# A change to a kernel

A Trainium2 kernel in Tile for eight cores. Each change is traced through the code before it is run; then its result is given, and at the end why.

## The inputs

From the reference program:

~~~python
kernel_name = 'mk_recurrent_d1_jaxref_r4_57a778'
~~~

The reference program's inputs, by name, type and shape, before any split over the cores:

~~~text
L0_attn_x: bfloat16 [16, 512, 256]
L0_attn_ln0_w: bfloat16 [256]
L0_attn_ln0_b: bfloat16 [256]
L0_attn_ln1_w: bfloat16 [256]
L0_attn_ln1_b: bfloat16 [256]
L0_attn_ln2_w: bfloat16 [256]
L0_attn_ln2_b: bfloat16 [256]
L0_attn_time_decay: bfloat16 [256]
L0_attn_time_first: bfloat16 [256]
L0_attn_tmk: bfloat16 [256]
L0_attn_tmv: bfloat16 [256]
L0_attn_tmr: bfloat16 [256]
L0_attn_Wk: bfloat16 [256, 256]
L0_attn_Wv: bfloat16 [256, 256]
L0_attn_Wr: bfloat16 [256, 256]
L0_attn_Wo: bfloat16 [256, 256]
L0_attn_cmk: bfloat16 [256]
L0_attn_cmr: bfloat16 [256]
L0_attn_Wfk: bfloat16 [1024, 256]
L0_attn_Wfr: bfloat16 [256, 256]
L0_attn_Wfv: bfloat16 [256, 1024]
L0_ffn_Wg: bfloat16 [256, 8]
L0_ffn_W1: bfloat16 [8, 256, 512]
L0_ffn_W2: bfloat16 [8, 512, 256]
~~~

## The kernel

This version passes the check below.

~~~python
import concourse.bass as bass
import concourse.tile as tile
from concourse import mybir
from concourse.masks import make_identity
from concourse.kernels.custom_comms.mesh import tile_mesh_allgather_device, tile_mesh_alltoall_device
F32 = mybir.dt.float32
BF = mybir.dt.bfloat16
I32 = mybir.dt.int32
A = mybir.AluOpType
ACT = mybir.ActivationFunctionType
AX = mybir.AxisListType
ET = mybir.EngineType
GROUPS = [list(range(8))]
EPS = 1e-5
CAP = 192
HC = CAP // 2
PENALTY = 5.0
BONUS = 8.0
VA = ["ln1_w", "ln1_b", "tmk", "tmv", "tmr", "time_decay", "time_first"]
VB = ["ln2_w", "ln2_b", "cmk", "cmr"]
class Op:
    __slots__ = ("eng", "deps", "users", "tab", "lat", "rank", "tens", "npend", "ready", "hot", "tail", "fin", "path")
class Ten:
    def __init__(self, make, cls=None):
        self.make, self.cls, self.t, self.left, self.live = make, cls, None, 0, False
    def __call__(self):
        if self.t is None:
            self.t = self.make()
        return self.t
    def __getitem__(self, k):
        return self()[k]
class Plan:
    HOP = {"P": 0.2, "A": 0.2, "D": 0.12, "G": 0.15, "S": 0.0}
    def __init__(self, slots):
        self.ops, self.wr, self.rd, self.slots = [], {}, {}, slots
        self.hot, self.bonus = False, 0.0
    def op(self, eng, cost=None, fn=None, r=(), w=(), lat=0.0, tab=None, tail=0.0, at=None):
        o = Op()
        o.eng = eng if isinstance(eng, dict) else {eng: (cost, fn)}
        o.tab, o.lat, o.tail, o.ready, o.users = tab, lat, tail, at or 0.0, []
        deps = {}
        for k in r:
            for q in self.wr.get(k, ()):
                deps[q] = None
        for k in w:
            for q in self.rd.get(k, ()):
                deps[q] = None
            if k in r:
                self.wr[k] = []
                self.rd[k] = []
        for k in r:
            if k not in w:
                self.rd.setdefault(k, []).append(o)
        for k in w:
            self.wr.setdefault(k, []).append(o)
        deps.pop(o, None)
        o.deps = list(deps)
        for q in o.deps:
            q.users.append(o)
        o.tens = []
        for k in list(r) + list(w):
            if isinstance(k, Ten) and k.cls and k not in o.tens:
                o.tens.append(k)
                k.left += 1
        o.hot, o.fin, o.rank = self.hot, None, self.bonus
        self.ops.append(o)
        return o
    def issue(self, penalty, tab0):
        ops = self.ops
        for o in reversed(ops):
            c = min(v[0] for v in o.eng.values())
            o.path = o.tail + c + o.lat + max((u.path for u in o.users), default=0.0) + 0.1
            o.rank += o.path
            o.npend = len(o.deps)
        free = {k: 0.0 for k in "PADGS"}
        cur, t = tab0, 0.0
        pend = [o for o in ops if o.npend == 0]
        slots = dict(self.slots)
        done, events, order = 0, [], []
        import heapq
        n = 0
        hots = [o for o in ops if o.hot]
        def est(h, depth):
            a = max(h.ready, t)
            for q in h.deps:
                if q.fin is None:
                    if depth > 2:
                        return 1e9
                    f = est(q, depth + 1) + min(v[0] for v in q.eng.values())
                else:
                    f = q.fin
                a = max(a, f + q.lat + 0.15)
            return a
        while done < len(ops):
            progress = True
            while progress:
                progress = False
                for e in "PADGS":
                    if free[e] > t + 1e-9:
                        continue
                    best, bs = None, -1e9
                    soon = min([est(h, 0) for h in hots if h.fin is None and e in h.eng] + [1e9])
                    for o in pend:
                        if e not in o.eng or o.ready > t + 1e-9:
                            continue
                        need = {}
                        for x in o.tens:
                            if not x.live:
                                need[x.cls] = need.get(x.cls, 0) + 1
                        if any(slots[c] < k for c, k in need.items()):
                            continue
                        c = o.eng[e][0]
                        if not o.hot and soon < t + c - 0.2:
                            continue
                        if len(o.eng) > 1:
                            other = [k for k in o.eng if k != e][0]
                            q = sum(p.eng[other][0] for p in pend if other in p.eng and p.rank > o.rank and p.ready <= t + 1e-9)
                            if max(free[other] - t, 0.0) + q + o.eng[other][0] < c:
                                continue
                        s = o.rank
                        if e == "A" and o.tab and o.tab != cur:
                            s -= penalty
                        if s > bs:
                            best, bs = o, s
                    if best is None:
                        continue
                    o = best
                    pend.remove(o)
                    c, fn = o.eng[e]
                    for x in o.tens:
                        if not x.live:
                            x.live = True
                            slots[x.cls] -= 1
                    if e == "A" and o.tab and o.tab != cur:
                        cur = o.tab
                        order.append(("tab", cur))
                        c += 1.3
                    free[e] = t + c
                    o.fin = t + c
                    heapq.heappush(events, (t + c, n, e, o))
                    n += 1
                    order.append((t, e, fn))
                    progress = True
            future = [o.ready for o in pend if o.ready > t + 1e-9]
            nt = min([events[0][0]] if events else [1e9])
            nt = min([nt] + future)
            assert nt < 1e8, "stuck"
            t = nt
            while events and events[0][0] <= t + 1e-9:
                _, _, e, o = heapq.heappop(events)
                done += 1
                for x in o.tens:
                    x.left -= 1
                    if x.left == 0:
                        slots[x.cls] += 1
                for u in o.users:
                    u.npend -= 1
                    hop = self.HOP[e] if (len(u.eng) > 1 or e not in u.eng) else 0.06
                    u.ready = max(u.ready, t + o.lat + hop)
                    if u.npend == 0:
                        pend.append(u)
        return order
def input_shard_spec():
    return {"L0_attn_x": (("core_a", "core_b", "hbm"), None, None)}
def kernel(tc: tile.TileContext, ins: dict, outs: list) -> None:
    nc = tc.nc
    T, S = nc.tensor, nc.scalar
    V, G = nc.vector, nc.gpsimd
    out = outs[0]
    x_d = ins["L0_attn_x"][:].flatten_outer_dims()
    zbuf = nc.dram_tensor("zslots", [8 * CAP, 256], BF)
    ybuf = nc.dram_tensor("yslots", [8 * CAP, 256], BF)
    with tc.tile_pool(name="cst", bufs=1) as cst, tc.tile_pool(name="big", bufs=1) as big, \
            tc.tile_pool(name="wk", bufs=2) as wk, tc.tile_pool(name="sm", bufs=1) as sm, \
            tc.tile_pool(name="ps", bufs=2, space=bass.MemoryType.PSUM) as ps, \
            tc.tile_pool(name="pm", bufs=3, space=bass.MemoryType.PSUM) as pm, tc.tile_pool(name="po_", bufs=2, space=bass.MemoryType.PSUM) as po_, \
            tc.tile_pool(name="pq", bufs=1, space=bass.MemoryType.PSUM) as pq:
        S.preload_act_table_set("natural_log_exp_and_others")
        x_sb = big.tile([128, 8, 256], BF, name="x_sb")
        xv = x_d.rearrange("(i p) c -> p i c", p=128)
        nc.sync.dma_start(out=x_sb[:, 0:4, :], in_=xv[:, 0:4, :])
        nc.sync.dma_start(out=x_sb[:, 4:8, :], in_=xv[:, 4:8, :])
        ident = cst.tile([128, 128], BF, name="ident")
        make_identity(nc, ident[:])
        wg = cst.tile([128, 2, 8], BF, name="wg")
        vrA = cst.tile([14, 128], BF, name="vrA")
        vrB = cst.tile([8, 128], BF, name="vrB")
        for i, n in enumerate(VA[:4]):
            nc.scalar.dma_start(out=vrA[2 * i:2 * i + 2, :], in_=ins["L0_attn_" + n][:].rearrange("(h p) -> h p", p=128))
        nc.sync.dma_start(out=wg[:], in_=ins["L0_ffn_Wg"][:].rearrange("(h p) e -> p h e", p=128))
        l0 = cst.tile([128, 512], BF, name="l0")
        for i, n in enumerate(VA[4:]):
            nc.sync.dma_start(out=vrA[8 + 2 * i:10 + 2 * i, :], in_=ins["L0_attn_" + n][:].rearrange("(h p) -> h p", p=128))
        nc.sync.dma_start(out=l0[:, 0:256], in_=ins["L0_attn_ln0_w"][:].rearrange("(o c) -> o c", o=1).broadcast_to([128, 256]))
        nc.sync.dma_start(out=l0[:, 256:512], in_=ins["L0_attn_ln0_b"][:].rearrange("(o c) -> o c", o=1).broadcast_to([128, 256]))
        nat = {}
        late = []
        for n in ["Wk", "Wv", "Wr", "Wo", "Wfr"]:
            nat[n] = cst.tile([128, 2, 256], BF, name="nat" + n)
            d_ = nc.sync.dma_start(out=nat[n][:], in_=ins["L0_attn_" + n][:].rearrange("(h p) c -> p h c", p=128))
            if n in ("Wo", "Wfr"):
                late.append(d_)
        natfk = big.tile([128, 8, 256], BF, name="zs")
        late.append(nc.sync.dma_start(out=natfk[:], in_=ins["L0_attn_Wfk"][:].rearrange("(h p) c -> p h c", p=128)))
        natfv = big.tile([128, 2, 1024], BF, name="ys")
        late.append(nc.sync.dma_start(out=natfv[:], in_=ins["L0_attn_Wfv"][:].rearrange("(h p) c -> p h c", p=128)))
        zero = cst.tile([128, 256], BF, name="zero")
        V.memset(zero[:], 0.0)
        late.append(nc.sync.dma_start(out=zbuf[:].rearrange("(p i) c -> p i c", p=128), in_=zero[:].unsqueeze(1).broadcast_to([128, 8 * CAP // 128, 256])))
        w1 = cst.tile([128, 16, 512], BF, name="w1")
        w2 = cst.tile([128, 32, 256], BF, name="w2")
        ones_bf = cst.tile([128, 128], BF, name="ones_bf")
        V.memset(ones_bf[:], 1.0)
        c40 = cst.tile([128, 1], F32, name="c40")
        V.memset(c40[:], 40.0)
        mhalf = cst.tile([128, 8], F32, name="mhalf")
        V.memset(mhalf[:], -0.5)
        exps = cst.tile([128, 8], F32, name="exps")
        for j in range(8):
            V.memset(exps[:, j:j + 1], 2.0 ** (-28 + 4 * j) if j < 7 else 4.0)
        steps = cst.tile([128, 10], F32, name="steps")
        for r_ in range(10):
            V.memset(steps[:, r_:r_ + 1], 8.0 ** -r_)
        idf = cst.tile([128, 128], F32, name="idf")
        make_identity(nc, idf[:])
        iot = cst.tile([128, 8], F32, name="iot")
        G.iota(iot[:], [[1, 8]], base=0, channel_multiplier=0, allow_small_or_imprecise_dtypes=True)
        gm = cst.tile([128, 8], F32, name="gm")
        G.memset(gm[:], 1.0)
        G.affine_select(gm[:], gm[:], [[-16, 8]], A.is_ge, 0.0, base=0, channel_multiplier=1)
        G.affine_select(gm[:], gm[:], [[16, 8]], A.is_ge, 0.0, base=15, channel_multiplier=-1)
        for i, n in enumerate(VB):
            G.dma_start(out=vrB[2 * i:2 * i + 2, :], in_=ins["L0_attn_" + n][:].rearrange("(h p) -> h p", p=128))
        srep = big.tile([128, 8, 8, 16], F32, name="kf1")
        G.tensor_copy(srep[:], idf[:].rearrange("p (j s) -> p s j", s=8).unsqueeze(2).broadcast_to([128, 8, 8, 16]))
        hT = big.tile([128, 2, 2, 514], BF, name="hTa")
        G.memset(hT[:, :, :, 0:2], 0.0)
        h2T = big.tile([128, 2, 2, 514], BF, name="hTb")
        G.memset(h2T[:, :, :, 0:2], 0.0)
        utri = cst.tile([128, 128], BF, name="utri")
        G.memset(utri[:], 1.0)
        G.affine_select(utri[:], utri[:], [[1, 128]], A.is_gt, 0.0, base=0, channel_multiplier=-1)
        hotp = cst.tile([128, 8, 18], BF, name="hotp")
        G.memset(hotp[:], 0.0)
        hot = hotp[:, :, 9:17]
        y = big.tile([128, 8, 256], BF, name="y")
        pps, aas, bbs = [], [], []
        for k in range(2):
            pps.append(cst.tile([128, 513], F32, name="pp%d" % k))
            aas.append(cst.tile([128, 514], BF, name="aa%d" % k))
            bbs.append(cst.tile([128, 514], BF, name="bb%d" % k))
            G.memset(pps[k][:, 0:1], -1e38)
            G.memset(aas[k][:, 0:1], 0.0)
            G.memset(bbs[k][:, 0:1], 0.0)
        B3 = [128, 8, 8]
        pl = Plan({"tp": 2, "mm": 3, "po": 2, "sr": 1, "t1": 1, "t2": 1, "hn": 2, "vsb": 2, "rc": 2, "H": 2, "mxx": 2, "mnn": 2, "ea": 2, "eb": 2, "er": 2, "Bv": 2, "den": 2, "num": 2, "gl": 2, "t": 2})
        op = pl.op
        def small(shape, name, dt=F32):
            return cst.tile(shape, dt, name=name)
        def ten(pool, shape, dt, name):
            return Ten(lambda: pool.tile(shape, dt, name=name), name)
        def arrive(key, at):
            op("S", 0.0, lambda: None, w=[key], at=at)
        for k_, at in (("x0", 3.2), ("x1", 4.5), ("wg", 5.0), ("vrA", 7.0), ("l0", 7.5), ("Wk", 8.3), ("Wv", 8.7), ("Wr", 9.1), ("vrB", 9.0),
                       ("const", 6.0), ("Wo", 16.0), ("Wfr", 16.5), ("Wfk", 18.0), ("Wfv", 20.0), ("w1", 30.0), ("w2", 36.0)):
            arrive(k_, at)
        mean, var, r, r0 = [small([128, 8], n) for n in ("mean", "var", "r", "r0")]
        pl.hot = True
        xT = big.tile([128, 2, 1024], BF, name="xT")
        def tposes(pt, src, n, off):
            for i in range(n):
                T.transpose(pt[:, off + i * 128:off + (i + 1) * 128], src(i), ident[:])
        for ch in range(2):
            pt = ten(ps, [128, 1024], BF, "tp")
            for hx in range(2):
                op("P", 0.43, lambda pt=pt, ch=ch, hx=hx: tposes(pt, lambda i: x_sb[:, 4 * hx + i, ch * 128:(ch + 1) * 128], 4, hx * 512), r=["x%d" % hx], w=[pt])
            op("A", 0.9, lambda pt=pt, ch=ch: S.copy(xT[:, ch, :], pt[:]), r=[pt], w=["xT"])
        def stats(src, lo_, n, mean_, var_, key, res, tag):
            st = small([128, n, 6], "st" + tag)
            for i in range(n):
                op("D", 0.335, lambda i=i: V.bn_stats(st[:, i, :], src[:, lo_ + i, :]), r=[key(i)], w=[(tag, "st")])
            me, mo = st[:, :, 1], st[:, :, 4]
            t = small([128, n], "stt" + tag)
            def f1():
                V.tensor_tensor(t[:], me, mo, A.subtract)
                V.tensor_tensor(var_, st[:, :, 2], st[:, :, 5], A.add)
                V.tensor_tensor(mean_, me, mo, A.add)
                V.tensor_tensor(t[:], t[:], t[:], A.mult)
                V.tensor_scalar(var_, var_, 1.0 / 256.0, EPS, A.mult, A.add)
                V.tensor_scalar(mean_, mean_, 0.5, None, A.mult)
                V.scalar_tensor_tensor(var_, t[:], 0.25, var_, A.mult, A.add)
            op("D", 0.6, f1, r=[(tag, "st")], w=res)
        stats(x_sb, 0, 8, mean[:], var[:], lambda i: "x%d" % (i // 4), ["mean", "var"], "x")
        def rsq_ops(dst, v, kin, kout, tag):
            op("A", 0.1, lambda: S.activation(dst, v, ACT.Ln), r=[kin], w=[(tag, "ln")], tab="exp")
            op("A", 0.1, lambda: S.activation(dst, dst, ACT.Exp, scale=-0.5), r=[(tag, "ln")], w=[kout], tab="exp")
        rsq_ops(r[:], var[:], "var", "r", "rx")
        plg = ten(po_, [128, 9, 8], F32, "po")
        def f():
            for ch in range(2):
                T.matmul(plg[:, 8, :], ones_bf[:], wg[:, ch, :], start=ch == 0, stop=ch == 1)
        op("P", 0.1, f, r=["wg"], w=[plg])
        def f():
            for i in range(8):
                for ch in range(2):
                    T.matmul(plg[:, i, :], xT[:, ch, i * 128:(i + 1) * 128], wg[:, ch, :], start=ch == 0, stop=ch == 1)
        op("P", 0.5, f, r=["wg", "xT"], w=[plg])
        cs, v2, mx, se, nmr = [small([128, 8], n) for n in ("cs", "v2", "mx", "se", "nmr")]
        lg = small(B3, "lg")
        pe = small([128, 8, 8], "pe")
        op("D", 0.08, lambda: V.tensor_copy(cs[:], plg[:, 8, :]), r=[plg], w=["cs"])
        op("D", 0.14, lambda: V.tensor_tensor(lg[:], mean[:].unsqueeze(2).broadcast_to(B3), cs[:].unsqueeze(1).broadcast_to(B3), A.mult), r=["mean", "cs"], w=["lg"])
        op("D", 0.14, lambda: V.tensor_tensor(lg[:], plg[:, 0:8, :], lg[:], A.subtract), r=[plg, "lg"], w=["lg"])
        op("D", 0.14, lambda: V.tensor_tensor(lg[:], lg[:], r[:].unsqueeze(2).broadcast_to(B3), A.mult), r=["lg", "r"], w=["lg"])
        op("D", 0.14, lambda: V.reduce_max(mx[:], lg[:], AX.X), r=["lg"], w=["mx"])
        op("D", 0.14, lambda: V.tensor_tensor(lg[:], lg[:], mx[:].unsqueeze(2).broadcast_to(B3), A.subtract), r=["lg", "mx"], w=["lg"])
        op("A", 0.15, lambda: S.activation(lg[:], lg[:], ACT.Exp), r=["lg"], w=["lg"], tab="exp")
        op("D", 0.14, lambda: V.reduce_sum(se[:], lg[:], AX.X), r=["lg"], w=["se"])
        op("D", 0.12, lambda: V.reciprocal(se[:], se[:]), r=["se"], w=["se"])
        op("D", 0.14, lambda: V.tensor_tensor(pe[:].rearrange("p e i -> p i e"), lg[:], se[:].unsqueeze(2).broadcast_to(B3), A.mult), r=["lg", "se"], w=["pe"])
        vals = small([128, 8, 8], "vals")
        op("G", 0.1, lambda: tile_mesh_alltoall_device(tc, vals[:], pe[:], replica_groups=GROUPS), r=["pe"], w=["vals"], lat=1.3)
        pl.hot = False
        def f():
            V.tensor_scalar(v2[:], var[:], -EPS, None, A.add)
            V.tensor_tensor(v2[:], v2[:], r[:], A.mult)
            V.tensor_tensor(v2[:], v2[:], r[:], A.mult)
            V.tensor_scalar(v2[:], v2[:], EPS, None, A.add)
        op("D", 0.5, f, r=["var", "r"], w=["v2"])
        rsq_ops(r0[:], v2[:], "v2", "r0a", "r0x")
        op("D", 0.08, lambda: V.tensor_tensor(r0[:], r0[:], r[:], A.mult), r=["r0a", "r"], w=["r0"])
        op("D", 0.08, lambda: V.scalar_tensor_tensor(nmr[:], mean[:], -1.0, r[:], A.mult, A.mult), r=["mean", "r"], w=["nmr"])
        vc, om = small([128, 22], "vc"), small([128, 22], "om")
        for key, vr_, lo_, n in (("vA", vrA, 0, 14), ("vB", vrB, 14, 8)):
            pv = ten(po_, [128, n], BF, "po")
            op("P", 0.1, lambda pv=pv, vr_=vr_, n=n: T.transpose(pv[:], vr_[:], ident[0:n, 0:n]), r=["vr" + key[1]], w=[pv])
            op("D", 0.1, lambda pv=pv, lo_=lo_, n=n: V.tensor_copy(vc[:, lo_:lo_ + n], pv[:]), r=[pv], w=[key])
            op("D", 0.1, lambda lo_=lo_, n=n: V.tensor_scalar(om[:, lo_:lo_ + n], vc[:, lo_:lo_ + n], -1.0, 1.0, A.mult, A.add), r=[key], w=["o" + key])
        col = {n: [vc[:, 2 * i + h:2 * i + h + 1] for h in range(2)] for i, n in enumerate(VA + VB)}
        ocol = {n: [om[:, 2 * i + h:2 * i + h + 1] for h in range(2)] for i, n in enumerate(VA + VB)}
        dec = small([128, 4], "dec")
        op("A", 0.1, lambda: S.activation(dec[:, 0:2], vc[:, 10:12], ACT.Exp), r=["vA"], w=["dec0"], tab="exp")
        op("D", 0.08, lambda: V.tensor_scalar(dec[:, 2:4], dec[:, 0:2], -1.0, None, A.mult), r=["dec0"], w=["dec"])
        wcol = [dec[:, 2 + h:3 + h] for h in range(2)]
        ucol = col["time_first"]
        ebase, iod, t8, t8b = [small([128, 8], n) for n in ("ebase", "iod", "t8", "t8b")]
        gidx, thr0 = small([128, 1], "gidx"), small([128, 1], "thr0")
        def f():
            V.tensor_scalar(t8[:], iot[:], 1.0, None, A.add)
            V.tensor_tensor(t8b[:], exps[:], gm[:], A.mult)
            V.tensor_tensor(t8[:], t8[:], gm[:], A.mult)
            V.reduce_sum(thr0[:], t8b[:], AX.X)
            V.reduce_sum(gidx[:], t8[:], AX.X)
            V.tensor_scalar(ebase[:], iot[:], float(CAP), None, A.mult)
            V.tensor_scalar(iod[:], iot[:], -1.0, 8.0, A.mult, A.add)
        op("D", 0.7, f, r=["const"], w=["const2"])
        z = big.tile([128, 8, 256], BF, name="z")
        x0 = big.tile([128, 8, 256], BF, name="x0")
        def ln_T(src, b, wn, bn, dst, keyin, keyout, tag, pool_rsq):
            m, v, rr = [small([128, 4], n + tag) for n in ("m1", "v1", "r1")]
            stats(src, 4 * b, 4, m[:], v[:], lambda i: (keyin, b, i // 2), [(tag, "m"), (tag, "v")], tag)
            if pool_rsq:
                op("G", 1.0, lambda: G.tensor_tensor(rr[:], v[:], mhalf[:, 0:4], A.pow), r=[(tag, "v")], w=[(tag, "r")])
            else:
                rsq_ops(rr[:], v[:], (tag, "v"), (tag, "r"), tag + "q")
            h = ten(wk, [128, 4, 256], BF, "hn")
            for i in range(4):
                op("D", 0.256, lambda i=i: V.tensor_scalar(h[:, i, :], src[:, 4 * b + i, :], m[:, i:i + 1], rr[:, i:i + 1], A.subtract, A.mult), r=[(tag, "m"), (tag, "r"), (keyin, b, i // 2)], w=[h])
            pt = ten(ps, [128, 2, 512], BF, "tp")
            for ch in range(2):
                def f(ch=ch):
                    for i in range(4):
                        T.transpose(pt[:, ch, i * 128:(i + 1) * 128], h[:, i, ch * 128:(ch + 1) * 128], ident[:])
                op("P", 0.35, f, r=[h], w=[pt])
                op("A", 0.66, lambda ch=ch: S.activation(dst[:, ch, b, 2:514], pt[:, ch, :], ACT.Identity, bias=col[bn][ch], scale=col[wn][ch]), r=[pt, "vB" if wn == "ln2_w" else "vA"], w=[(keyout, b, ch), (keyout, b)])
        for b in range(2):
            zz = ten(wk, [128, 4, 256], BF, "hn")
            for i in range(4):
                ti = 4 * b + i
                op("D", 0.256, lambda zz=zz, i=i, ti=ti: V.tensor_scalar(zz[:, i, :], x_sb[:, ti, :], mean[:, ti:ti + 1], r0[:, ti:ti + 1], A.subtract, A.mult), r=["mean", "r0"], w=[zz])
            for hx in range(2):
                op("D", 0.335, lambda zz=zz, hx=hx: V.tensor_tensor(zz[:, 2 * hx:2 * hx + 2], zz[:, 2 * hx:2 * hx + 2], l0[:, 0:256].unsqueeze(1).broadcast_to([128, 2, 256]), A.mult), r=[zz, "l0"], w=[("zz", b, hx), zz])
                def addb(E, zz=zz, hx=hx, b=b):
                    E.tensor_tensor(x0[:, 4 * b + 2 * hx:4 * b + 2 * hx + 2, :], zz[:, 2 * hx:2 * hx + 2], l0[:, 256:512].unsqueeze(1).broadcast_to([128, 2, 256]), A.add)
                op({"D": (0.335, lambda f=addb: f(V)), "G": (1.1, lambda f=addb: f(G))}, r=[("zz", b, hx), "l0", zz], w=[("x0", b, hx)])
            ln_T(x0, b, "ln1_w", "ln1_b", hT, "x0", "hT", "a%d" % b, False)
        for i in range(8):
            op("A", 0.45, lambda i=i: S.activation(z[:, i, :], x_sb[:, i, :], ACT.Identity, bias=nmr[:, i:i + 1], scale=r[:, i:i + 1]), r=["nmr", "r"], w=["z"])
        def wTp(n):
            pt = ten(ps, [128, 2, 256], BF, "tp")
            def f():
                for ch in range(2):
                    for oh in range(2):
                        T.transpose(pt[:, ch, oh * 128:(oh + 1) * 128], nat[n][:, oh, ch * 128:(ch + 1) * 128], ident[:])
            op("P", 0.4, f, r=[n], w=[pt])
            return pt
        def wT(n, mixer, vk):
            pt = wTp(n)
            res = cst.tile([128, 2, 2, 256], BF, name="T" + n)
            for ch in range(2):
                for k, c_ in ((0, col), (1, ocol)):
                    op({"A": (0.36, lambda k=k, ch=ch, c_=c_: S.mul(res[:, k, ch, :], pt[:, ch, :], c_[mixer][ch])),
                        "D": (0.4, lambda k=k, ch=ch, c_=c_: V.tensor_scalar(res[:, k, ch, :], pt[:, ch, :], c_[mixer][ch], None, A.mult))}, r=[pt, vk, "o" + vk], w=["T" + n])
            return res
        def anycopy(dst, src, ca, cd, r, w, tail=0.0):
            op({"A": (ca, lambda: S.copy(dst(), src())), "D": (cd, lambda: V.tensor_copy(dst(), src()))}, r=r, w=w, tail=tail)
        WkT, WvT, WrT = wT("Wk", "tmk", "vA"), wT("Wv", "tmv", "vA"), wT("Wr", "tmr", "vA")
        WoT = cst.tile([128, 2, 256], BF, name="TWo")
        pto = wTp("Wo")
        anycopy(lambda: WoT[:], lambda: pto[:], 0.48, 0.6, [pto], ["TWo"])
        WfrT = wT("Wfr", "cmr", "vB")
        WfkT = cst.tile([128, 2, 1024], BF, name="TWfk")
        WfvT = cst.tile([128, 8, 256], BF, name="TWfv")
        for ch in range(2):
            pt = ten(ps, [128, 1024], BF, "tp")
            def f(pt=pt, ch=ch):
                for hb in range(8):
                    T.transpose(pt[:, hb * 128:(hb + 1) * 128], natfk[:, hb, ch * 128:(ch + 1) * 128], ident[:])
            op("P", 0.7, f, r=["Wfk"], w=[pt])
            op("A", 0.9, lambda pt=pt, ch=ch: S.copy(WfkT[:, ch, :], pt[:]), r=[pt], w=["TWfk"])
        for k in range(2):
            pt = ten(ps, [128, 4, 256], BF, "tp")
            def f(pt=pt, k=k):
                for hb in range(4):
                    for ch in range(2):
                        T.transpose(pt[:, hb, ch * 128:(ch + 1) * 128], natfv[:, ch, (4 * k + hb) * 128:(4 * k + hb + 1) * 128], ident[:])
            op("P", 0.7, f, r=["Wfv"], w=[pt])
            op("A", 0.9, lambda pt=pt, k=k: S.mul(WfvT[:, 4 * k:4 * k + 4, :], pt[:], 0.5), r=[pt], w=["TWfv"])
        pl.hot = True
        pr_ = ten(pq, [128, 8, 64], F32, "sr")
        def f():
            for s_ in range(8):
                rep_ = T.matmul(pr_[:, s_, :], srep[:, s_].rearrange("p g j -> p (g j)"), vals[:].rearrange("p r i -> p (r i)"), start=True, stop=True)
            for d_ in late:
                tc.add_manual_dep(d_.ins, rep_.ins.name, mybir.DependencyInfo(mybir.DependencyClass.Sync, mybir.DependencyReason.DATA), reason="the exchange goes ahead of these loads")
        for w_, src in ((w1, ins["L0_ffn_W1"][:].rearrange("e (h p) f -> p (e h) f", p=128)), (w2, ins["L0_ffn_W2"][:].rearrange("e (h p) d -> p (e h) d", p=128))):
            k_ = w_.shape[1] // 2
            for q in range(2):
                late.append(nc.sync.dma_start(out=w_[:, q * k_:(q + 1) * k_, :], in_=src[:, q * k_:(q + 1) * k_, :]))
        op("P", 1.3, f, r=["vals", "const"], w=[pr_])
        vr = small([128, 512], "vr")
        anycopy(lambda: vr[:], lambda: pr_[:].rearrange("p s f -> p (s f)"), 0.48, 0.6, [pr_], ["vr"])
        junk = sm.tile([128, 512], BF, name="junk")
        thr, lo, scl, nb = [small([128, 1], n) for n in ("thr", "lo", "scl", "nb")]
        t7 = small([128, 7], "t7")
        stp, gst = small([128, 10], "stp"), small([128, 10], "gst")
        def count(thr_, key, rnd):
            c, n, g = small([128, 1], "cnt%d" % (rnd % 2)), small([128, 1], "ngt%d" % (rnd % 2)), small([128, 7], "ge%d" % (rnd % 2))
            op("D", 0.663, lambda: V.tensor_scalar(junk[:], vr[:], thr_, 0.0, A.is_ge, A.add, accum_out=c[:]), r=["vr", key], w=[("c", rnd)])
            pc = ten(pq, [128, 8], F32, "sr")
            op("P", 0.35, lambda: T.matmul(pc[:], c[:].broadcast_to([128, 128]), gm[:], start=True, stop=True), r=[("c", rnd)], w=[pc])
            op("D", 0.08, lambda: V.tensor_scalar(g[:], pc[:, 0:7], 1024.0, 0.0, A.is_ge, A.add, accum_out=n[:]), r=[pc], w=[("n", rnd)])
            return g, n
        g0, n0 = count(thr0[:], "const2", 99)
        op("D", 0.08, lambda: V.tensor_tensor(t7[:], g0[:], exps[:, 0:7], A.mult), r=[("n", 99)], w=["t7"])
        op("D", 0.08, lambda: V.reduce_max(lo[:], t7[:], AX.X), r=["t7"], w=[("lo", 0)])
        op("D", 0.07, lambda: V.tensor_scalar(scl[:], lo[:], 2.0 ** -28, 2.0, A.max, A.mult), r=[("lo", 0)], w=["scl"])
        op("D", 0.13, lambda: V.tensor_scalar(stp[:], steps[:], scl[:], None, A.mult), r=["scl"], w=["stp"])
        op("D", 0.13, lambda: V.tensor_scalar(gst[:], stp[:], gidx[:], None, A.mult), r=["stp", "const2"], w=["gst"])
        op("D", 0.07, lambda: V.tensor_tensor(thr[:], lo[:], gst[:, 0:1], A.add), r=[("lo", 0), "gst"], w=[("thr", 0)])
        for rnd in range(9):
            g_, n_ = count(thr[:], ("thr", rnd), rnd)
            if rnd < 8:
                op("D", 0.07, lambda rnd=rnd: V.tensor_tensor(nb[:], lo[:], gst[:, rnd + 1:rnd + 2], A.add), r=[("lo", rnd), "gst", ("thr", rnd)], w=[("nb", rnd)])
                op("D", 0.13, lambda rnd=rnd, n_=n_: V.scalar_tensor_tensor(thr[:], n_[:], stp[:, rnd:rnd + 1], nb[:], A.mult, A.add), r=[("n", rnd), ("nb", rnd)], w=[("thr", rnd + 1)])
            op("D", 0.13, lambda rnd=rnd, n_=n_: V.scalar_tensor_tensor(lo[:], n_[:], stp[:, rnd:rnd + 1], lo[:], A.mult, A.add), r=[("n", rnd), ("lo", rnd)] + ([("nb", rnd)] if rnd < 8 else []), w=[("lo", rnd + 1)])
        thrs = small([128, 8, 1], "thrs")
        op("G", 0.1, lambda: tile_mesh_allgather_device(tc, thrs[:], lo[:], "R p f -> S p R f", replica_groups=GROUPS), r=[("lo", 9)], w=["thrs"], lat=1.6)
        sel, key, q3, ov = [small(B3, n) for n in ("sel", "key", "q3", "ov")]
        kmx, gw, smx, hg, slf = [small([128, 8], n) for n in ("kmx", "gw", "smx", "hg", "slf")]
        def chain(fns, first, lastk):
            prev = first
            for i, (c, fn) in enumerate(fns):
                nxt = [lastk] if i == len(fns) - 1 else [(lastk, i)]
                op("D", c, fn, r=prev, w=nxt)
                prev = nxt
        chain([
            (0.14, lambda: V.tensor_tensor(sel[:], pe[:], thrs[:].rearrange("p e f -> p (e f)").unsqueeze(2).broadcast_to(B3), A.is_ge)),
            (0.14, lambda: V.tensor_tensor(key[:], pe[:], sel[:], A.mult)),
            (0.14, lambda: V.scalar_tensor_tensor(key[:], sel[:], -1.0, key[:], A.add, A.add)),
            (0.14, lambda: V.reduce_max(kmx[:], key[:].rearrange("p e i -> p i e"), AX.X)),
            (0.08, lambda: V.tensor_scalar(kmx[:], kmx[:], 0.0, -2.0, A.is_ge, A.mult)),
            (0.14, lambda: V.tensor_tensor(q3[:], pe[:], kmx[:].unsqueeze(1).broadcast_to(B3), A.add)),
            (0.14, lambda: V.tensor_tensor(key[:], key[:], q3[:], A.max)),
            (0.14, lambda: V.reduce_max(gw[:], key[:].rearrange("p e i -> p i e"), AX.X)),
            (0.14, lambda: V.tensor_tensor(sel[:], key[:], gw[:].unsqueeze(1).broadcast_to(B3), A.is_equal)),
            (0.14, lambda: V.tensor_tensor(sel[:], sel[:], iod[:].unsqueeze(2).broadcast_to(B3), A.mult)),
            (0.14, lambda: V.reduce_max(smx[:], sel[:].rearrange("p e i -> p i e"), AX.X)),
            (0.14, lambda: V.tensor_tensor(hot, sel[:], smx[:].unsqueeze(1).broadcast_to(B3), A.is_equal)),
        ], ["thrs", "pe", "const2"], "hot")
        op("D", 0.08, lambda: V.tensor_scalar(hg[:], gw[:], 0.5, None, A.mult), r=["hot"], w=["hg"])
        prk_ = ten(pq, [128, 8, 9], F32, "sr")
        def f():
            T.matmul(prk_[:], utri[:], hotp[:, :, 9:18], start=True, stop=False)
            for d in range(1, 9):
                T.matmul(prk_[:], ones_bf[:], hotp[:, :, 9 - d:18 - d], start=False, stop=d == 8)
        op("P", 0.9, f, r=["hot"], w=[prk_])
        rk = small([128, 8, 9], "rk")
        slot, mxi, mxf = small([128, 8], "slot", I32), small([128, 1], "mxi", I32), small([128, 1], "mxf")
        op("D", 0.14, lambda: V.tensor_copy(rk[:], prk_[:]), r=[prk_], w=["rk"])
        chain([
            (0.11, lambda: V.tensor_scalar(ov[:], rk[:, :, 0:8], float(CAP), 8192.0, A.is_ge, A.mult)),
            (0.14, lambda: V.tensor_tensor(ov[:], ov[:], rk[:, :, 0:8], A.add)),
            (0.14, lambda: V.tensor_tensor(ov[:], ov[:], ebase[:].unsqueeze(2).broadcast_to(B3), A.add)),
            (0.14, lambda: V.tensor_tensor(ov[:], ov[:], hot, A.mult)),
            (0.14, lambda: V.reduce_sum(slf[:], ov[:].rearrange("p e i -> p i e"), AX.X)),
            (0.08, lambda: V.tensor_copy(slot[:], slf[:])),
        ], ["rk"], "slot")
        op("D", 0.08, lambda: V.reduce_max(mxf[:], rk[:, :, 8], AX.X), r=["rk"], w=["mxf"])
        op("D", 0.08, lambda: V.tensor_copy(mxi[:], mxf[:]), r=["mxf"], w=["mxi"])
        pl.hot = False
        last = G.to_reg(8 * CAP - 1)
        spc = small([128, 8], "spc")
        for i in range(8):
            def f(i=i):
                G.memset(spc[:, i:i + 1], 0.0)
                d_ = G.indirect_dma_start(zbuf[:], bass.IndirectOffsetOnAxis(slot[:, i:i + 1], 0), z[:, i, :], None, bounds_check=last, oob_is_err=False)
                if i:
                    tc.declare_no_dep(d_.ins, group="scatter", reason="slots are distinct")
                tc.add_to_no_dep_group("scatter", d_.ins)
            op("G", 0.99, f, r=["slot", "z"], w=["zbuf"], lat=2.0)
        rw = big.tile([128, 2, 1024], BF, name="rw")
        x1 = x0
        xk2 = big.tile([128, 2, 2, 512], BF, name="xk2")
        kfs = [big.tile([128, 8, 512], BF, name="kf%d" % b) for b in range(2)]
        def proj(W, nW, b, oh, after=()):
            pk = ten(pm, [128, 512], F32, "mm")
            def f():
                n = 0
                for which in range(2):
                    for ch in range(2):
                        T.matmul(pk[:], W[:, which, ch, oh * 128:(oh + 1) * 128], hT[:, ch, b, 2 - which:514 - which], start=n == 0, stop=n == 3)
                        n += 1
            op("P", 1.2, f, r=[nW, ("hT", b)] + list(after), w=[pk])
            return pk
        def tt(out_, a, b_, alu, r, w, both=True):
            d = {"D": (0.335, lambda: V.tensor_tensor(out_(), a(), b_(), alu))}
            if both:
                d["G"] = (1.11, lambda: G.tensor_tensor(out_(), a(), b_(), alu))
            op(d, r=r, w=w)
        def wkv(g):
            b, oh = g // 2, g % 2
            pk = proj(WkT, "TWk", b, oh, [("ppd", g - 1)] if g else [])
            pp, aa, bb = pps[g % 2], aas[g % 2], bbs[g % 2]
            kp, ka, kb = ("pp", g % 2), ("aa", g % 2), ("bb", g % 2)
            op("D", 1.12, lambda: V.tensor_tensor_scan(pp[:, 1:513], wcol[oh].broadcast_to([128, 512]), pk[:], -1e38, A.add, A.max), r=["dec", pk], w=[kp, ("ppd", g)])
            H = ten(wk, [128, 512], BF, "H")
            op("D", 0.6, lambda: V.tensor_tensor(H[:], pk[:], pp[:, 0:512], A.subtract), r=[kp, pk, ("ppd", g)], w=[H])
            mxx, mnn = ten(wk, [128, 2, 512], BF, "mxx"), ten(wk, [128, 2, 512], BF, "mnn")
            for dst, alu in ((mnn, A.min), (mxx, A.max)):
                op("D", 0.263, lambda dst=dst, alu=alu: V.tensor_scalar(dst[:, 0, :], H[:], wcol[oh], 0.0, A.subtract, alu), r=[H, "dec"], w=[dst])
                op("D", 0.263, lambda dst=dst, alu=alu: V.tensor_scalar(dst[:, 1, :], H[:], ucol[oh], 0.0, A.add, alu), r=[H, "vA"], w=[dst])
            ea, eb = ten(wk, [128, 2, 512], BF, "ea"), ten(wk, [128, 2, 512], BF, "eb")
            op("A", 0.95, lambda: S.activation(eb[:], mnn[:], ACT.Exp), r=[mnn], w=[eb], tab="exp")
            op("A", 0.95, lambda: S.activation(ea[:], mxx[:], ACT.Exp, scale=-1.0), r=[mxx], w=[ea], tab="exp")
            pv, pr = proj(WvT, "TWv", b, oh, [("ppd", g)]), proj(WrT, "TWr", b, oh, [("ppd", g)])
            vsb = ten(wk, [128, 512], BF, "vsb")
            op("A", 0.48, lambda: S.copy(vsb[:], pv[:]), r=[pv], w=[vsb])
            rc = ten(wk, [128, 512], F32, "rc")
            er = ten(wk, [128, 512], BF, "er")
            op("A", 0.57, lambda: S.activation(rc[:], pr[:], ACT.Relu, bias=c40[:]), r=[pr], w=[rc])
            op("A", 0.61, lambda: S.activation(er[:], rc[:], ACT.Exp, scale=-1.0, bias=c40[:]), r=[rc], w=[er], tab="exp")
            op("G", 0.58, lambda: G.tensor_scalar(er[:], er[:], 1.0, 1.0, A.add, A.mult), r=[er], w=[er])
            Bv = ten(wk, [128, 2, 512], BF, "Bv")
            tt(lambda: Bv[:, 0, :], lambda: eb[:, 0, :], lambda: vsb[:], A.mult, [eb, vsb], [("bv", g, 0), Bv])
            tt(lambda: Bv[:, 1, :], lambda: eb[:, 1, :], lambda: vsb[:], A.mult, [eb, vsb], [("bv", g, 1), Bv])
            op("D", 1.12, lambda: V.tensor_tensor_scan(bb[:, 1:513], ea[:, 0, :], eb[:, 0, :], 0.0, A.mult, A.add), r=[ea, eb], w=[kb, ("bbd", g)])
            den, num = ten(wk, [128, 512], BF, "den"), ten(wk, [128, 512], BF, "num")
            tt(lambda: den[:], lambda: bb[:, 0:512], lambda: ea[:, 1, :], A.mult, [kb, ("bbd", g), ea], [den])
            tt(lambda: den[:], lambda: den[:], lambda: eb[:, 1, :], A.add, [den, eb], [den])
            tt(lambda: den[:], lambda: den[:], lambda: er[:], A.mult, [den, er], [den])
            ld = ten(wk, [128, 512], F32, "rc")
            op("A", 0.52, lambda: S.activation(ld[:], den[:], ACT.Ln), r=[den], w=[ld], tab="exp")
            op("A", 0.52, lambda: S.activation(den[:], ld[:], ACT.Exp, scale=-1.0), r=[ld, den], w=[den], tab="exp")
            op("D", 1.12, lambda: V.tensor_tensor_scan(aa[:, 1:513], ea[:, 0, :], Bv[:, 0, :], 0.0, A.mult, A.add), r=[ea, ("bv", g, 0), Bv], w=[ka, ("aad", g)])
            tt(lambda: num[:], lambda: aa[:, 0:512], lambda: ea[:, 1, :], A.mult, [ka, ("aad", g), ea], [num])
            tt(lambda: num[:], lambda: num[:], lambda: Bv[:, 1, :], A.add, [num, Bv, ("bv", g, 1)], [num])
            tt(lambda: rw[:, oh, b * 512:(b + 1) * 512], lambda: num[:], lambda: den[:], A.mult, [num, den], [("rw", b)])
        def post(b):
            for i2 in range(2):
                po = ten(po_, [128, 2, 256], F32, "po")
                ti = 4 * b + 2 * i2
                def f(po=po, ti=ti):
                    for i in range(2):
                        for ch in range(2):
                            T.matmul(po[:, i, :], rw[:, ch, (ti + i) * 128:(ti + i + 1) * 128], WoT[:, ch, :], start=ch == 0, stop=ch == 1)
                op("P", 0.65, f, r=[("rw", b), "TWo"], w=[po])
                op("D", 0.6, lambda po=po, ti=ti: V.tensor_tensor(x1[:, ti:ti + 2, :], x0[:, ti:ti + 2, :], po[:], A.add), r=[po, ("x0", b, i2)], w=[("x1", b, i2)])
            ln_T(x1, b, "ln2_w", "ln2_b", h2T, "x1", "h2T", "b%d" % b, b == 1)
            for ch in range(2):
                t1, t2 = ten(sm, [128, 512], BF, "t1"), ten(sm, [128, 512], BF, "t2")
                op("D", 0.263, lambda t1=t1, ch=ch: V.tensor_scalar(t1[:], h2T[:, ch, b, 2:514], col["cmk"][ch], None, A.mult), r=[("h2T", b, ch)], w=[t1])
                op("D", 0.263, lambda t2=t2, ch=ch: V.tensor_scalar(t2[:], h2T[:, ch, b, 1:513], ocol["cmk"][ch], None, A.mult), r=[("h2T", b, ch), "ovB"], w=[t2])
                tt(lambda ch=ch: xk2[:, ch, b, :], lambda t1=t1: t1[:], lambda t2=t2: t2[:], A.add, [t1, t2], [("xk2", b)])
        s_sb = big.tile([128, 8, 256], BF, name="s_sb")
        TAIL = 14.0
        def cmix(b):
            kf = kfs[b]
            for hb in range(8):
                pk = ten(pm, [128, 512], F32, "mm")
                def f(pk=pk, hb=hb):
                    for ch in range(2):
                        T.matmul(pk[:], WfkT[:, ch, hb * 128:(hb + 1) * 128], xk2[:, ch, b, :], start=ch == 0, stop=ch == 1)
                op("P", 0.55, f, r=[("xk2", b), "TWfk"], w=[pk])
                op("A", 0.48, lambda pk=pk, hb=hb: S.activation(kf[:, hb, :], pk[:], ACT.Relu), r=[pk], w=[("kfr", b, hb)])
                tt(lambda hb=hb: kf[:, hb, :], lambda hb=hb: kf[:, hb, :], lambda hb=hb: kf[:, hb, :], A.mult, [("kfr", b, hb)], [("kf", b)])
            for i2 in range(2):
                ti = 4 * b + 2 * i2
                prk = ten(pm, [128, 2, 256], F32, "mm")
                def f(prk=prk, i2=i2):
                    for i in range(2):
                        n = 0
                        for which in range(2):
                            for ch in range(2):
                                o_ = 2 - which + (2 * i2 + i) * 128
                                T.matmul(prk[:, i, :], h2T[:, ch, b, o_:o_ + 128], WfrT[:, which, ch, :], start=n == 0, stop=n == 3)
                                n += 1
                op("P", 1.2, f, r=[("h2T", b), "TWfr"], w=[prk])
                thf = Ten(lambda b=b, i2=i2: cst.tile([128, 2, 256], BF, name="thf%d" % (2 * b + i2)))
                op("A", 0.48, lambda thf=thf, prk=prk: S.activation(thf[:], prk[:], ACT.Tanh, scale=0.5), r=[prk], w=[thf], tab="gelu")
                pkv = ten(po_, [128, 2, 256], F32, "po")
                def f(pkv=pkv, i2=i2):
                    for i in range(2):
                        for hb in range(8):
                            T.matmul(pkv[:, i, :], kf[:, hb, (2 * i2 + i) * 128:(2 * i2 + i + 1) * 128], WfvT[:, hb, :], start=hb == 0, stop=hb == 7)
                op("P", 2.5, f, r=[("kf", b), "TWfv"], w=[pkv])
                t = ten(wk, [128, 2, 256], BF, "t")
                op("D", 0.66, lambda t=t, thf=thf, pkv=pkv: V.scalar_tensor_tensor(t[:], thf[:], 1.0, pkv[:], A.add, A.mult), r=[thf, pkv], w=[t])
                tt(lambda t=t: t[:], lambda t=t: t[:], lambda ti=ti: x1[:, ti:ti + 2, :], A.add, [t, ("x1", b, i2)], [t])
                for i in range(2):
                    op("D", 0.2, lambda t=t, i=i, ti=ti: V.tensor_scalar(s_sb[:, ti + i, :], t[:, i, :], hg[:, ti + i:ti + i + 1], None, A.mult), r=[t, "hg"], w=["s"], tail=TAIL)
        zs = big.tile([HC, 16, 256], BF, name="zs")
        zsT = big.tile([128, 2, 8 * CAP], BF, name="zsT")
        ys = big.tile([HC, 16, 256], BF, name="ys")
        def moe_all():
            for k in range(4):
                op("S", 0.8, lambda k=k: nc.sync.dma_start(out=zs[:, 4 * k:4 * k + 4, :], in_=zbuf[2 * CAP * k:2 * CAP * (k + 1), :].rearrange("(i p) c -> p i c", p=HC)), r=["zbuf"], w=[("zs", k)], lat=2.0)
                pt = ten(ps, [128, 2, 2 * CAP], BF, "tp")
                def f(pt=pt, k=k):
                    for ch in range(2):
                        for i in range(4):
                            T.transpose(pt[:, ch, i * HC:(i + 1) * HC], zs[:, 4 * k + i, ch * 128:(ch + 1) * 128], ident[0:HC, 0:HC])
                op("P", 0.7, f, r=[("zs", k)], w=[pt])
                anycopy(lambda k=k: zsT[:, :, k * 2 * CAP:(k + 1) * 2 * CAP], lambda pt=pt: pt[:], 0.7, 0.85, [pt], [("zsT", k)])
                for e in (2 * k, 2 * k + 1):
                    gl = ten(wk, [128, 4, CAP], BF, "gl")
                    for fp in range(2):
                        ph = ten(pm, [128, 2, CAP], F32, "mm")
                        def f(ph=ph, e=e, fp=fp):
                            for f_ in range(2):
                                for ch in range(2):
                                    ff = 2 * fp + f_
                                    T.matmul(ph[:, f_, :], w1[:, 2 * e + ch, ff * 128:(ff + 1) * 128], zsT[:, ch, e * CAP:(e + 1) * CAP], start=ch == 0, stop=ch == 1)
                        op("P", 0.5, f, r=[("zsT", k), "w1"], w=[ph])
                        op("A", 0.38, lambda ph=ph, gl=gl, fp=fp: S.activation(gl[:, 2 * fp:2 * fp + 2, :], ph[:], ACT.Gelu), r=[ph], w=[gl], tab="gelu")
                    po = ten(po_, [HC, 2, 256], F32, "po")
                    def f(po=po, gl=gl, e=e):
                        for st_ in range(2):
                            for f_ in range(4):
                                T.matmul(po[:, st_, :], gl[:, f_, st_ * HC:(st_ + 1) * HC], w2[:, 4 * e + f_, :], start=f_ == 0, stop=f_ == 3)
                    op("P", 1.2, f, r=[gl, "w2"], w=[po])
                    anycopy(lambda e=e: ys[:, 2 * e:2 * e + 2, :], lambda po=po: po[:], 0.48, 0.6, [po], [("ys", k)])
                op("S", 0.8, lambda k=k: nc.sync.dma_start(out=ybuf[2 * CAP * k:2 * CAP * (k + 1), :].rearrange("(i p) c -> p i c", p=HC), in_=ys[:, 4 * k:4 * k + 4, :]), r=[("ys", k)], w=["ybuf"], lat=2.0)
        op("G", 1.74, lambda: G.memset(y[:], 0.0), w=["y0"])
        for g in range(4):
            pl.bonus = BONUS if g < 2 else 0.0
            wkv(g)
            if g % 2:
                post(g // 2)
        moe_all()
        for i in range(8):
            op("G", 0.96, lambda i=i: G.indirect_dma_start(y[:, i, :], None, ybuf[:], bass.IndirectOffsetOnAxis(slot[:, i:i + 1], 0), bounds_check=last, oob_is_err=False), r=["ybuf", "slot", "y0"], w=["y"], lat=2.0, tail=TAIL)
        for b in range(2):
            pl.bonus = BONUS if b == 0 else 0.0
            cmix(b)
        order = pl.issue(PENALTY, "exp")
        with tc.manual_schedule(engines={ET.PE, ET.Activation, ET.DVE, ET.Pool}):
            for it in order:
                if it[0] == "tab":
                    S.preload_act_table_set("natural_log_exp_and_others" if it[1] == "exp" else "gelu_and_others")
                else:
                    it[2]()
            cnt_r = nc.values_load(mxi[0:1, 0:1], engines=[ET.PE, ET.Activation, ET.DVE], min_val=0, max_val=1024)
            with tc.If(cnt_r > CAP):
                zT = big.tile([128, 2, 1024], BF, name="xT")
                for ch in range(2):
                    pt = ps.tile([128, 1024], BF, name="tp")
                    for i in range(8):
                        T.transpose(pt[:, i * 128:(i + 1) * 128], z[:, i, ch * 128:(ch + 1) * 128], ident[:])
                    S.copy(zT[:, ch, :], pt[:])
                hf32 = sm.tile(B3, F32, name="hf32")
                V.tensor_copy(hf32[:], hot)
                V.memset(y[:], 0.0)
                for e in range(8):
                    for hf in range(2):
                        glf = big.tile([128, 4, 512], BF, name="rw")
                        for ff in range(4):
                            ph = pm.tile([128, 512], F32, name="mm")
                            for ch in range(2):
                                T.matmul(ph[:], w1[:, 2 * e + ch, ff * 128:(ff + 1) * 128], zT[:, ch, hf * 512:(hf + 1) * 512], start=ch == 0, stop=ch == 1)
                            S.activation(glf[:, ff, :], ph[:], ACT.Gelu)
                        for i in range(4):
                            po = pm.tile([128, 256], F32, name="mm")
                            for f in range(4):
                                T.matmul(po[:], glf[:, f, i * 128:(i + 1) * 128], w2[:, 4 * e + f, :], start=f == 0, stop=f == 3)
                            ti = hf * 4 + i
                            V.scalar_tensor_tensor(y[:, ti, :], po[:], hf32[:, e, ti:ti + 1], y[:, ti, :], A.mult, A.add)
            of = out[:].flatten_outer_dims().rearrange("(r i p) c -> p r i c", r=8, p=128)
            for q in range(4):
                ti = 2 * q
                tg = wk.tile([128, 2, 256], BF, name="den")
                for i in range(2):
                    S.activation(tg[:, i, :], y[:, ti + i, :], ACT.Tanh, scale=hg[:, ti + i:ti + i + 1])
                V.scalar_tensor_tensor(tg[:], tg[:], 1.0, y[:, ti:ti + 2, :], A.add, A.mult)
                V.tensor_tensor(tg[:], tg[:], s_sb[:, ti:ti + 2, :], A.mult)
                mine = wk.tile([128, 2, 256], BF, name="mine")
                V.tensor_tensor(mine[:], tg[:], x_sb[:, ti:ti + 2, :], A.add)
                every = big.tile([128, 8, 512], BF, name=["zs", "zsT", "kf0", "ys"][q])
                tile_mesh_allgather_device(tc, every[:], mine[:].rearrange("p i c -> p (i c)"), "R p f -> S p R f", replica_groups=GROUPS)
                for i in range(2):
                    nc.sync.dma_start(out=of[:, :, ti + i, :], in_=every[:, :, i * 256:(i + 1) * 256])
~~~

## The check

Each version is built for the chip and then run in the instruction-level simulator with its race detector on. The run must end, and the outputs must be finite and agree with the reference within bounds. A version can fail by a data race, a semaphore race, a deadlock, NaN or inf, wrong values, a read of memory that it has not written, or a refusal by the build. The simulator fills memory that was never written with NaN and refuses most reads of bytes that still belong to an earlier tile. Tile gives a tile its slot at its first write; tiles of one tag take their slots in the order in which the code first writes them, while other ready work may be reordered; a deadlock over slots is found when the kernel is built.

## Change 1, to the kernel above

~~~diff
--- before.py
+++ after.py
@@ -1,6 +1,7 @@
 import concourse.bass as bass
 import concourse.tile as tile
 from concourse import mybir
+from concourse.libnrt import PhysicalAddress, get_dma_mask_from_physical, logical_to_physical_core_id
 from concourse.masks import make_identity
 from concourse.kernels.custom_comms.mesh import tile_mesh_allgather_device, tile_mesh_alltoall_device
 F32 = mybir.dt.float32
@@ -175,6 +176,7 @@
             tc.tile_pool(name="ps", bufs=2, space=bass.MemoryType.PSUM) as ps, \
             tc.tile_pool(name="pm", bufs=3, space=bass.MemoryType.PSUM) as pm, tc.tile_pool(name="po_", bufs=2, space=bass.MemoryType.PSUM) as po_, \
             tc.tile_pool(name="pq", bufs=1, space=bass.MemoryType.PSUM) as pq:
+        pid = nc.sync.partition_id()
         S.preload_act_table_set("natural_log_exp_and_others")
         x_sb = big.tile([128, 8, 256], BF, name="x_sb")
         xv = x_d.rearrange("(i p) c -> p i c", p=128)
@@ -706,16 +708,25 @@
                             ti = hf * 4 + i
                             V.scalar_tensor_tensor(y[:, ti, :], po[:], hf32[:, e, ti:ti + 1], y[:, ti, :], A.mult, A.add)
             of = out[:].flatten_outer_dims().rearrange("(r i p) c -> p r i c", r=8, p=128)
-            for q in range(4):
-                ti = 2 * q
-                tg = wk.tile([128, 2, 256], BF, name="den")
-                for i in range(2):
-                    S.activation(tg[:, i, :], y[:, ti + i, :], ACT.Tanh, scale=hg[:, ti + i:ti + i + 1])
-                V.scalar_tensor_tensor(tg[:], tg[:], 1.0, y[:, ti:ti + 2, :], A.add, A.mult)
-                V.tensor_tensor(tg[:], tg[:], s_sb[:, ti:ti + 2, :], A.mult)
-                mine = wk.tile([128, 2, 256], BF, name="mine")
-                V.tensor_tensor(mine[:], tg[:], x_sb[:, ti:ti + 2, :], A.add)
-                every = big.tile([128, 8, 512], BF, name=["zs", "zsT", "kf0", "ys"][q])
-                tile_mesh_allgather_device(tc, every[:], mine[:].rearrange("p i c -> p (i c)"), "R p f -> S p R f", replica_groups=GROUPS)
-                for i in range(2):
-                    nc.sync.dma_start(out=of[:, :, ti + i, :], in_=every[:, :, i * 256:(i + 1) * 256])
+            every = [cst.tile([128, 2, 8, 512], BF, name=n) for n in ("w1", "w2")]
+            with tc.collective(replica_groups=GROUPS, shared_outs=[e_[:] for e_ in every], sems=4) as cc:
+                for q in range(4):
+                    ti = 2 * q
+                    ev = every[q // 2][:, q % 2]
+                    tg = wk.tile([128, 2, 256], BF, name="den")
+                    for i in range(2):
+                        S.activation(tg[:, i, :], y[:, ti + i, :], ACT.Tanh, scale=hg[:, ti + i:ti + i + 1])
+                    V.scalar_tensor_tensor(tg[:], tg[:], 1.0, y[:, ti:ti + 2, :], A.add, A.mult)
+                    V.tensor_tensor(tg[:], tg[:], s_sb[:, ti:ti + 2, :], A.mult)
+                    V.tensor_tensor(x_sb[:, ti:ti + 2, :], tg[:], x_sb[:, ti:ti + 2, :], A.add)
+                    for arm in tc.SwitchCoreId([ET.Pool]):
+                        rank = arm.logical % 8
+                        ph = [logical_to_physical_core_id(arm.logical - rank + k, arm.node_id_4, trn_type="TRN2") for k in range(8)]
+                        masks = [get_dma_mask_from_physical(p_, ph[0]) for p_ in ph]
+                        d = PhysicalAddress.from_phys(ph[0])
+                        cc.remote_dma(ev[:, rank, :], x_sb[:, ti:ti + 2, :].rearrange("p i c -> p (i c)"), remote_sem=cc.sems[q], pid=d.pnc, routing_id=d.rid, dma_engine_mask=masks[rank])
+                        if rank == 0:
+                            cc.wait_inc(cc.sems[q], sum(bin(m_).count("1") for m_ in masks), acquire=[ev])
+                    with tc.If(pid == 0):
+                        for i in range(2):
+                            nc.sync.dma_start(out=of[:, :, ti + i, :], in_=ev[:, :, i * 256:(i + 1) * 256])
~~~

### Trace

1. The diff, hunk by hunk.
   - Hunk 1 imports `PhysicalAddress`, `get_dma_mask_from_physical` and `logical_to_physical_core_id`.
   - Hunk 2 adds `pid = nc.sync.partition_id()`, a register value on SP, read at the start.
   - Hunk 3 drops the tiles `mine` and `every` (tags zs, zsT, kf0, ys), the four `tile_mesh_allgather_device` calls and the unconditional stores. It adds two `[128, 2, 8, 512]` BF tiles under tags `w1` and `w2`, a collective with four semaphores, an in-place add into `x_sb`, a remote DMA per core and round, a wait on rank 0, and stores under `tc.If(pid == 0)`.

2. Imports and `pid`. The value is SP's own, and the only consumer, `tc.If(pid == 0)`, contains only `nc.sync.dma_start`. The body has no instruction of another engine, so no engine branches on a register it lacks. SP is not in the engine set of `manual_schedule`. The register is never rewritten.

3. Space for the tags. The old `w1` is `[128, 16, 512]`: 8192 elements, 16384 bytes per partition. The old `w2` is `[128, 32, 256]`: also 16384 bytes. The new tile is 2*8*512 = 8192 elements, the same 16384 bytes. Both are in `cst` with `bufs=1`, so the slots do not grow. The tag `mine` disappears, so the total does not rise.

4. Are the old `w1` and `w2` still read when remote data lands? Their readers are the PE matmuls of `moe_all` and those inside `tc.If(cnt_r > CAP)`. Both precede the collective in program order. The new tiles take those slots, so locally they wait for PE. The remote side is the harder half: core 5 could finish early and write into core 0's `w1` while core 0 still multiplies. The line that speaks to this is `shared_outs=[e_[:] for e_ in every]`. It declares the destinations to the collective, whose ready signals the peers wait for. The internals of that handshake are not printed, but both destinations are listed.

5. Destination addresses, by hand. For q=0, `ev = every[0][:, 0]`; q=1 gives `every[0][:, 1]`; q=2 gives `every[1][:, 0]`; q=3 gives `every[1][:, 1]`. Each is `[128, 8, 512]`. Rank 0 writes columns `ev[:, 0, :]`, rank 3 `ev[:, 3, :]`, rank 7 `ev[:, 7, :]`, each `[128, 512]`. The source `x_sb[:, ti:ti+2, :]` rearranged is `[128, 512]`. Shapes and dtype match, and the eight destinations are disjoint. Round 1 arriving while SP stores round 0 touches the other half of the tile.

6. Semaphore count. Every arm builds `masks` from all eight physical ids to `ph[0]`. Sender `rank` uses `masks[rank]`, and rank 0 waits for the sum of the set bits of all eight masks. Rank 0's own copy goes through the same call, so its bits are counted as well. If each used engine posts one increment, the wait equals the total exactly, so it cannot pass early. The Trainium skill says only the full count means all data landed. Here several DMAs share one semaphore, the case that skill's DMA page warns of, but the wait is for the grand total, so no partial fill can meet it. Each round has its own `cc.sems[q]`, so increments from round 2 cannot satisfy round 1.

7. Can the wait hang? On Pool, core 0 issues its send for q and then waits. Cores 1 to 7 never wait, so they run on through q=3. Their sends depend on their own ACT and DVE work and on the collective's ready signals. Nothing on core 0 that Pool delays is needed by them after readiness. Core 0's own round-1 DVE work does not depend on Pool's wait. No cycle appears. The removed allgathers took their own waits with them.

8. The in-place add `V.tensor_tensor(x_sb[...], tg[:], x_sb[...], A.add)`. Output and second input coincide exactly, element for element, all BF in SBUF from partition 0. Earlier readers of `x_sb` (the transposes, `bn_stats`, `z`, `zz`) are tracked as reads before this write. The overflow branch uses `z`, not `x_sb`. The remote DMA reads rows ti and ti+1, which later rounds do not write: q=0 covers 0-1, q=1 covers 2-3, q=3 covers 6-7. The source therefore stays stable while in flight.

9. The read of `ev` on SP. On core 0 the wait is marked `acquire=[ev]`, which ties the arrival to the tile, so the later `dma_start` from `ev` is ordered behind Pool's wait. On other cores no bytes of `ev` are filled, but `pid == 0` skips the read there. The store indices are unchanged: `of[:, :, ti + i, :]` against `ev[:, :, i*256:(i+1)*256]`, both `[128, 8, 256]`.

10. Names. `ph` now holds a list and `d` a `PhysicalAddress`. The plan's functions ran in `for it in order` before this point and bind `ph` as default arguments, so nothing late sees the new values.

11. Transposes beside remote writes: the Trainium skill warns of DMA crossbar transposes meeting remote writes. This kernel transposes on PE only, so the hazard is absent.

12. Outputs on cores 1 to 7. Previously every core stored all of `out`; now only core 0 does. Is `out` on the others examined? `input_shard_spec` shards only the input, and each core formerly produced the same full result, so the output is a replica. Whether the check reads one replica or all is not in the printed lines. If all are read, unwritten bytes appear as NaN. The gate is explicit, and core 0 alone yields the complete tensor.

13. Weighing. The arithmetic, counts, slots and ordering all close. The riskiest new access is the remote write into core 0's reused `w1` slot, closed by `shared_outs`, with its matching read closed by `acquire=[ev]`. The remaining doubt is the unwritten `out` on seven cores, which would show as NaN if compared. The forecast is that the version passes, with that doubt as the main risk.

Verdict before the run: it passes the check (chance of passing: 62 in 100).

### Result

The version passed the check.

## Why change 1 passed

A near version read memory that it had not written, or went out of bounds:

~~~text
concourse.bass_interp.WorkerFailure: Worker process crashed during simulation: 2 (exit code 1), 3 (exit code 1), 4 (exit code 1), 5 (exit code 1), 6 (exit code 1), 7 (exit code 1), 8 (exit code 1)
Worker 2 raised RuntimeError: Attempt to read data for sbuf tensor w1_2201 (id: 253) accessed memory that's potentially conflicting with
- w1_158 (line 211, id: 20)
(The other workers' errors are in this exception's `raised`, and on stderr.)
~~~

From that version to this one:

~~~diff
--- before.py
+++ after.py
@@ -177,4 +177,5 @@
             tc.tile_pool(name="pm", bufs=3, space=bass.MemoryType.PSUM) as pm, tc.tile_pool(name="po_", bufs=2, space=bass.MemoryType.PSUM) as po_, \
             tc.tile_pool(name="pq", bufs=1, space=bass.MemoryType.PSUM) as pq:
+        pid = nc.sync.partition_id()
         S.preload_act_table_set("natural_log_exp_and_others")
         x_sb = big.tile([128, 8, 256], BF, name="x_sb")
@@ -727,4 +728,5 @@
                         if rank == 0:
                             cc.wait_inc(cc.sems[q], sum(bin(m_).count("1") for m_ in masks), acquire=[ev])
-                    for i in range(2):
-                        nc.sync.dma_start(out=of[:, :, ti + i, :], in_=ev[:, :, i * 256:(i + 1) * 256])
+                    with tc.If(pid == 0):
+                        for i in range(2):
+                            nc.sync.dma_start(out=of[:, :, ti + i, :], in_=ev[:, :, i * 256:(i + 1) * 256])
~~~

The easiest place to break is the read of `ev` on the seven cores that receive nothing. Each `cc.remote_dma` goes to `ph[0]`, so only rank 0's `w1` and `w2` tiles are filled, and only rank 0 executes the arm with `cc.wait_inc(..., acquire=[ev])`.

The near version stored from `ev` on every core. Seven workers (2 to 8, worker 1 absent) crashed. Worker 2's read of `w1_2201` met bytes "potentially conflicting with" `w1_158`, the earlier `w1` weight tile. The other workers' texts are not printed, so the same cause there is likely. The rule comes from the stated check: most reads of bytes that still belong to an earlier tile are refused. The added lines, `pid = nc.sync.partition_id()` and `with tc.If(pid == 0):`, skip that read off core 0.

On core 0 the store comes after the wait's declaration. `cc.wait_inc` executes nothing itself; it makes later accesses to `ev` wait for the count, here the set bits of all eight masks. The store stands after the join, where it waits for the largest count over the arms. `shared_outs` lists both reused tiles for the peers' handshake, whose code is not printed.

On a chip. No chip run of this version is shown, and a pass in the simulator leaves that open.

The trace in hindsight. Step 9 decided it: no bytes of `ev` are filled off core 0 and `pid == 0` skips the read.

Two steps misdescribe the wait. Step 7, "core 0 issues its send for q and then waits": by default `cc.wait_inc` executes nothing and holds no engine. Step 9, "ordered behind Pool's wait": there is no Pool wait; the store itself waits for the count because `acquire=[ev]` names its source.

Step 6 assumed one increment per used engine, and step 4 rested on the unprinted handshake; the pass is consistent with both. The result settles step 12's doubt for this check: that seven cores no longer store to `out` did not fail it. Step 13 names the write into the reused slot as riskiest, though the near run broke on the read.

To carry over. When an all-gather becomes sends to one core, check that every read of the destination tile is confined to that core, and that the read's wait is declared by `acquire=` on the same tile.
